# A change to a kernel

A Trainium2 kernel in raw Bass. Each change is traced through the code before it is run; then its result is given, and at the end why.

## The inputs

The reference program's inputs, by name, type and shape:

~~~text
x: float32 [1, 128, 256]
ctx_1024: float32 [1, 12544, 256]
mask_BxSxS2_bf0: bool [1, 128, 12544]
L0_xattn_Wq: float32 [256, 256]
L0_xattn_bq: float32 [256]
L0_xattn_Wk: float32 [256, 256]
L0_xattn_bk: float32 [256]
L0_xattn_Wv: float32 [256, 256]
L0_xattn_bv: float32 [256]
L0_attn_Wqvk: float32 [256, 768]
L0_attn_Wo: float32 [256, 256]
L0_ffn_w_gate: float32 [768, 256]
L0_ffn_w_up: float32 [768, 256]
L0_ffn_w_down: float32 [256, 768]
~~~

## The kernel

This version passes the check below. Parts that the changes do not touch are left out, as marked.

~~~python
import concourse.bass as bass
from concourse import mybir
from contextlib import ExitStack
H = 16
HD = 16
D = H * HD
Q = 128
SK = 12544
F = 768
P = 128
DC = D // P
KT = SK // P
T = 7
NB = KT // T
BK = T * P
HK = BK // 2
HT = H // DC
PR = H // 2
SLOTS = 3
STRIDE = SLOTS + 1
SR = 96
VW = HD + 1
VIA_ACT = (1, 3, 5, 7, 9, 11, 13, 15)
NA = len(VIA_ACT)
ND = H - NA
PIECES = 4
PIECE_AFTER = (9, 11, 13, 15)
BUFFER = [[(par * H + h) % 3 for h in range(H)] for par in range(2)]
UP = (6, 8)
GROUPS = [range(g + w * UP[0], g + UP[0] + w * UP[1]) for g in range(0, T * PR, sum(UP)) for w in range(2)]
UNITS = len(GROUPS)
SLOTS_P = 4
V_TILES = [range(t, min(t + 2, T)) for t in range(0, T, 2)]
NV = len(V_TILES)
PROJECTIONS = (("k", 0, 0), None, ("v", 0), None, ("k", 0, 1), None, ("v", 1), None,
               ("k", 1, 0), None, ("v", 2), None, ("k", 1, 1), None, ("v", 3), None)
ROOT_GUESS = 1597463007.0
LEAST = -3.0e38
MAGIC = 12582912.0
BIG = -float(2 ** 60)
BLOCK = 32
FT = F // P
FH = F // 2
LAG = H // 2
PREPARE_SLOTS = (5, 3)
WARM_FIRST = 14
WARM = (15, 13, 8, 10, 14, 18, 6, 2)
def perceiver_layer(nc: bass.Bass, x_d, ctx_d, maskn_d, maskt_d, wqn_d, wqr_d, bqn_d, bqr_d, wk_d, bk_d, wv_d, bv_d,
# ... lines 49 to 51 left out
    ALU, ACT, AX = mybir.AluOpType, mybir.ActivationFunctionType, mybir.AxisListType
    k_hi_d = nc.dram_tensor("k_hi_scratch", [NB, DC, P, BK], f32, kind="Internal").ap()
    k_lo_d = nc.dram_tensor("k_lo_scratch", [NB, DC, P, BK], f32, kind="Internal").ap()
    v_d = nc.dram_tensor("v_scratch", [NB, P, T * H * VW], f32, kind="Internal").ap()
    with ExitStack() as stack_of_contexts:
        enter = stack_of_contexts.enter_context
        def sb(name, shape, dt=f32):
            return enter(nc.sbuf_tensor(name, shape, dt))
        def sem(name):
            return enter(nc.semaphore(name))
        early = sb("early", [P, 2 * DC * BK + 2 * BK + 2 * T * H * VW])
        ctx_t = early[:, 0:DC * BK]
        staged = early[:, DC * BK:DC * BK + BK].bitcast(bf16).rearrange("p (b k) -> p b k", b=2)
        run_early = early[:, DC * BK + BK:2 * DC * BK].bitcast(bf16).rearrange("p (h k) -> p h k", h=2)
        o1 = 2 * DC * BK
        run_middle = early[:, o1:o1 + 2 * BK].bitcast(bf16).rearrange("p (h k) -> p h k", h=4)
        o2 = o1 + 2 * BK
        v_new = early[:, o2:o2 + 2 * T * H * VW].rearrange("p (b t h w) -> p b t h w", b=2, t=T, h=H)
        WN = 3 * DC * F
        w_raw = early[:, 0:WN]
        late = early[:, WN:WN + 4096]
        k_hi = sb("k_hi", [P, 2, DC, BK], f32r)
        k_lo = sb("k_lo", [P, DC, BK], f32r)
        k_stack = sb("k_stack", [P, 2, PR, BK], f32r)
        ctx_parts = k_stack[:, 1, :, :].rearrange("p (b c l) k -> p b c l k", b=2, c=2)
        ctx_hi, ctx_lo = ctx_parts[:, :, 0], ctx_parts[:, :, 1]
# ... lines 78 to 84 left out
        q_pad = sb("q_pad", [P, H, Q], f32r)
# ... lines 86 to 90 left out
        run_late = sb("run_late", [P, NA - 6, BK], bf16)
# ... lines 92 to 102 left out
        big_eye = sb("big_eye", [P, P], bf16)
# ... lines 104 to 107 left out
        mask_b = sb("mask_b", [P, 2, BK], bf16)
# ... lines 109 to 114 left out
        block_max = sb("block_max", [P, 2, H])
        row_max = sb("row_max", [P, H])
        peak = sb("peak", [P, 2])
# ... lines 118 to 124 left out
        ps_a = enter(nc.psum_tensor("ps_a", [P, 7, 512], f32))
        ps_k = enter(nc.psum_tensor("ps_k", [P, 512], f32))
        ps_v = ps_a[:, 6, :]
        UNIT_BANK = (0, UP[0] // 2)
# ... lines 129 to 135 left out
        ctx_in = sem("ctx_in")
        mask_in = [sem(f"mask_in{i}") for i in range(2)]
        mask_t_in = [sem(f"mask_t_in{i}") for i in range(2)]
        hi_stored = [[sem(f"hi_stored{i}{m}") for m in range(DC)] for i in range(2)]
        lo_stored = [sem(f"lo_stored{m}") for m in range(DC)]
# ... lines 141 to 145 left out
        ctx_hi_ready, ctx_split, w_split = sem("ctx_hi_ready"), sem("ctx_split"), sem("w_split")
        high_chunk, low_context = sem("high_chunk"), sem("low_context")
        max_copied, run_taken = sem("max_copied"), sem("run_taken")
        k_projected, v_projected, v_evacuated = (sem(n) for n in ("k_projected", "v_projected", "v_evacuated"))
        hi_ready, lo_ready = sem("hi_ready"), sem("lo_ready")
        max_scored, max_taken = sem("max_scored"), sem("max_taken")
        row_max_ready, max_rows_ready, max_rows_set = sem("row_max_ready"), sem("max_rows_ready"), sem("max_rows_set")
# ... lines 153 to 186 left out
        hidden_t = middle[:, 0:F].rearrange("p (t q) -> p t q", t=FT)
        def wq_rows(c, first, end):
            at, end = (c * PR + first) * P, (c * PR + end) * P
            return down_w[:, at:end] if at < FT * D else wq_rest[:, at - FT * D:end - FT * D]
        def scored_in(slot):
            return (1, slot + LAG) if slot < H - LAG else (0, slot - (H - LAG))
        def running(h):
            k = VIA_ACT.index(h)
            return run_early[:, k, :] if k < 2 else run_middle[:, k - 2, :] if k < 6 else run_late[:, k - 6, :]
        block = enter(nc.Block())
        @block.sync
        def _(sp):
            sp.dma_start(x0[:], x_d).then_inc(x_in, 16)
            sp.dma_start(ctx_t, ctx_d[0]).then_inc(ctx_in, 16)
            sp.dma_start(w_kv[:, 0:DC * D], wk_d.rearrange("p c n -> p (c n)")).then_inc(wkv_in, 16)
            sp.dma_start(w_kv[:, DC * D:], wv_d.rearrange("p c n -> p (c n)")).then_inc(wkv_in, 16)
# ... lines 203 to 213 left out
            for slot in range(STRIDE):
                sp.dma_start(bqr[slot::STRIDE, :], bqr_d[0:2 * HD, :]).then_inc(rows_in, 16)
                if slot:
                    sp.dma_start(row_mask[slot::STRIDE, 0:2], pairmask_d[0:2 * HD, :]).then_inc(rows_in, 16)
            sp.dma_start(row_mask[SLOTS::STRIDE, 2:4], pairmask_d[0:2 * HD, :]).then_inc(rows_in, 16)
            sp.dma_start(bv[:], bv_d).then_inc(bv_in, 16)
            sp.dma_start(wqvk[:], wqvk_d).then_inc(attn_w_in, 16)
            sp.dma_start(wo[:], wo_d).then_inc(attn_w_in, 16)
            def load(s, par):
                sp.wait_ge(ctx_split, s * PIECES)
                sp.dma_start(ctx_t, ctx_d[s]).then_inc(ctx_in, 16)
            def store(s, par):
                for m in range(DC):
                    sp.wait_ge(hi_ready, (s * DC + m + 1) * 2)
                    sp.dma_start(k_hi_d[s, m], k_hi[:, par, m, :].bitcast(f32)).then_inc(hi_stored[par][m], 16)
                    sp.wait_ge(lo_ready, (s * DC + m + 1) * 2)
                    sp.dma_start(k_lo_d[s, m], k_lo[:, m, :].bitcast(f32)).then_inc(lo_stored[m], 16)
                sp.wait_ge(v_evacuated, s * NV + NV)
                sp.dma_start(v_d[s], v_new[:, par].rearrange("p t h w -> p (t h w)")).then_inc(v_stored[par], 16)
            with sp.Fori(1, NB // 2) as i:
                load(i * 2, 0)
                store(i * 2 - 2, 0)
                load(i * 2 + 1, 1)
                store(i * 2 - 1, 1)
            def load_keys(b, par):
                for m in range(DC):
                    for slot in range(1, STRIDE):
                        src = (k_lo_d if slot == 2 else k_hi_d)[b, m]
                        sp.dma_start(k_stack[slot::STRIDE, par, m * PR // 2:(m + 1) * PR // 2, :].bitcast(f32),
                                     src.rearrange("(p r) k -> r p k", r=2 * HD)).then_inc(stack_in[par], 16)
            def load_values(b, par):
                sp.dma_start(v_in[:, par * T * H * VW:(par + 1) * T * H * VW], v_d[b]).then_inc(v_back[par], 16)
            def wait_keys_stored(b):
                for m in range(DC):
                    sp.wait_ge(hi_stored[b][m], 16)
                    sp.wait_ge(lo_stored[m], 16 * (b + 1))
            wait_keys_stored(0)
            load_keys(0, 0)
            store(NB - 2, 0)
            store(NB - 1, 1)
# ... lines 254 to 282 left out
        def _(pool):
# ... lines 284 to 288 left out
            for n, (fill, value) in enumerate(fills[:-2]):
                nc.gpsimd.memset(fill, value).then_inc(consts_set, 1)
                pool.wait_ge(consts_set, n + 1)
            def split_context(s, par, first):
                pool.wait_ge(ctx_hi_ready, s + 1)
                for n in range(PIECES):
                    if not first:
                        pool.wait_ge(run_taken, (s - 2) * NA + VIA_ACT.index(PIECE_AFTER[n]) + 1)
                    c, half = n // 2, slice(n % 2 * HK, (n % 2 + 1) * HK)
                    nc.gpsimd.tensor_tensor(ctx_lo[:, par, c, half], ctx_t[:, c * BK:(c + 1) * BK][:, half],
                                            ctx_hi[:, par, c, half].bitcast(f32), ALU.subtract).then_inc(ctx_split, 1)
            def load_rows(s, par, first):
                if not first:
                    pool.wait_ge(mask_in[par], (s - par) * 8)
                    pool.wait_ge(max_scored, (s - 1) * H)
                pool.dma_start(mask_b[:, par, :], maskn_d[s].bitcast(u8)).then_inc(mask_in[par], 16)
            pool.wait_ge(high_chunk, 1)
            nc.gpsimd.tensor_tensor(ctx_lo[:, 0, 0, :], ctx_t[:, 0:BK], ctx_hi[:, 0, 0, :].bitcast(f32),
                                    ALU.subtract).then_inc(ctx_split, PIECES)
            pool.wait_ge(ctx_split, PIECES)
            load_rows(0, 0, True)
            load_rows(1, 1, True)
# ... lines 311 to 326 left out
            with pool.Fori(1, NB // 2) as i:
# ... lines 328 to 330 left out
                load_rows(i * 2 + 1, 1, False)
            pool.wait_ge(v_projected, NB * NV)
            pool.wait_ge(ctx_split, NB * PIECES)
            nc.gpsimd.memset(k_stack[SR:SR + 1, 1, :, :].bitcast(f32), 1.0).then_inc(consts_set, 1)
            pool.wait_ge(max_scored, NB * H)
            for b in range(2):
                pool.wait_ge(mask_in[b], NB * 8)
                pool.dma_start(mask_b[:, b, :], maskt_d[b].bitcast(u8)).then_inc(mask_t_in[b], 16)
            with pool.Fori(1, NB // 2) as i:
                for par in range(2):
                    b = i * 2 + par
                    pool.wait_ge(mask_t_in[par], i * 16)
                    pool.wait_ge(scored, (b - 1) * UNITS)
                    pool.dma_start(mask_b[:, par, :], maskt_d[b].bitcast(u8)).then_inc(mask_t_in[par], 16)
        @block.scalar
        def _(act):
            def high_context(s, par):
                act.wait_ge(ctx_in, s * 16 + 16)
                nc.scalar.copy(ctx_hi[:, par].rearrange("p c k -> p (c k)"), ctx_t).then_inc(ctx_hi_ready, 1)
            act.wait_ge(ctx_in, 16)
            nc.scalar.copy(ctx_hi[:, 0, 0, :], ctx_t[:, 0:BK]).then_inc(high_chunk, 1)
            nc.scalar.copy(ctx_hi[:, 0, 1, :], ctx_t[:, BK:2 * BK]).then_inc(ctx_hi_ready, 1)
            act.wait_ge(wqn_in, 16)
            for rows, pairs in ((wq_rows(0, 0, PR), wqn[:, 0, :]), (wq_rows(1, 0, PR // 2), wqn[:, 1, 0:D // 2]),
                                (wq_rows(1, PR // 2, PR), wqn[:, 1, D // 2:])):
                nc.scalar.copy(rows.rearrange("p (n s) -> p n s", s=STRIDE),
                               pairs.unsqueeze(2).to_broadcast([P, pairs.shape[1], STRIDE])).then_inc(wq_spread, 1)
            act.wait_ge(bk_in, 16)
            act.wait_ge(consts_set, 5)
            def evacuate_keys(s, par, m, n, first):
                act.wait_ge(k_projected, (s * DC + m) * 2 + n + 1)
                if not first and n == 0:
                    act.wait_ge(hi_stored[par][m], (s - par) * 8)
                nc.scalar.activation(k_hi[:, par, m, n * HK:(n + 1) * HK], ps_k[:, 0:HK], ACT.Identity,
                                     bias=bk[:, m:m + 1]).then_inc(hi_ready, 1)
            def evacuate_values(s, par, k):
                act.wait_ge(v_projected, s * NV + k + 1)
                tiles = V_TILES[k]
                nc.scalar.copy(v_new[:, par, tiles[0]:tiles[-1] + 1, :, 0:HD],
                               ps_v[:, 0:len(tiles) * D].rearrange("p (t h d) -> p t h d", t=len(tiles), h=H)
                               ).then_inc(v_evacuated, 1)
            def copy_scores(s, par, h):
                k = VIA_ACT.index(h)
                act.wait_ge(max_scored, s * H + h + 1)
                scores = ps_a[:, 2 * BUFFER[par][h]:2 * BUFFER[par][h] + 2, 0:HK]
                if isinstance(s, int) and s == 0:
                    nc.scalar.copy(running(h).rearrange("p (n k) -> p n k", n=2), scores).then_inc(run_taken, 1)
                else:
                    act.wait_ge(run_taken, s * NA + k - 1)
                    nc.scalar.copy(staged[:, (par * NA + k) % 2, :].rearrange("p (n k) -> p n k", n=2),
                                   scores).then_inc(max_copied, 1)
            def evacuate(s, par, first, last=False):
                def prepare():
                    if not first:
                        act.wait_ge(max_scored, (s - 1) * H)
                    if not last:
                        if not (first and par == 0):
                            act.wait_ge(v_projected, s * NV)
                        high_context(s + 1, 1 - par)
                if not first:
                    prepare()
                    act.wait_ge(v_stored[par], (s - par) * 8)
                for slot, work in enumerate(PROJECTIONS):
                    if first and slot == PREPARE_SLOTS[par]:
                        prepare()
                    if work and work[0] == "v":
                        evacuate_values(s, par, work[1])
                    if work and work[0] == "k":
                        evacuate_keys(s, par, work[1], work[2], first)
                    of_last, h = scored_in(slot)
                    if h in VIA_ACT and not (of_last and first and par == 0):
                        copy_scores(s - of_last, (1 - par) if of_last else par, h)
# ... lines 403 to 409 left out
            for h in range(LAG, H):
                if h in VIA_ACT:
                    copy_scores(NB - 1, 1, h)
# ... lines 413 to 431 left out
            def copy_odd(g):
                act.wait_ge(probs_turned, g + 1)
                nc.scalar.copy(s_probs_t[:, 4 * g:4 * g + 4, :].rearrange("p h q -> p (h q)"),
                               turn_banks[g]).then_inc(odd_copied, 1)
# ... lines 436 to 466 left out
        def _(dve):
            steps = [0]
            def link(instruction):
                steps[0] += 1
                instruction.then_inc(dve_steps, 1)
                dve.wait_ge(dve_steps, steps[0])
            def layernorm(src):
                link(nc.vector.bn_stats(stats[:, 0:6], src))
                link(nc.vector.bn_aggr(stats[:, 8:10], stats[:, 0:6]))
                link(nc.vector.tensor_scalar(small[:, 0:1], stats[:, 9:10], 1e-5, None, ALU.add))
                nc.vector.tensor_scalar(small[:, 1:2], small[:, 0:1], -0.5, None, ALU.mult)
                link(nc.vector.tensor_scalar(small[:, 2:3].bitcast(i32), small[:, 0:1].bitcast(i32), -0.5, ROOT_GUESS,
                                             ALU.mult, ALU.add))
                for n in range(3):
                    y, better = small[:, 2 + n:3 + n], small[:, 3 + n:4 + n]
                    link(nc.vector.tensor_scalar(small[:, 6:7], y, y, small[:, 1:2], ALU.mult, ALU.mult))
                    link(nc.vector.tensor_scalar(better, small[:, 6:7], 1.5, y, ALU.add, ALU.mult))
                return nc.vector.tensor_scalar(xn[:], src, stats[:, 8:9], small[:, 5:6], ALU.subtract, ALU.mult)
            def copy_turned(nth, psum):
                dve.wait_ge(transposed, nth)
                nc.vector.tensor_copy(xt[:, :, :].rearrange("p c q -> p (c q)"), psum).then_inc(transposed_copied, 1)
# ... lines 488 to 501 left out
            def low_keys(s, par, m, n):
                half = slice(n * HK, (n + 1) * HK)
                dve.wait_ge(hi_ready, (s * DC + m) * 2 + n + 1)
                if n == 0 and not (isinstance(s, int) and s == 0):
                    dve.wait_ge(lo_stored[m], s * 16)
                nc.vector.scalar_tensor_tensor(k_lo[:, m, half], ps_k[:, 0:HK], bk[:, m:m + 1],
                                               k_hi[:, par, m, half].bitcast(f32), ALU.add,
                                               ALU.subtract).then_inc(lo_ready, 1)
# ... lines 510 to 539 left out
            def maximum(s, par, h):
                if h in VIA_ACT:
                    k = VIA_ACT.index(h)
                    if not (isinstance(s, int) and s == 0):
                        dve.wait_ge(max_copied, (s - 1) * NA + k + 1)
                        nc.vector.tensor_tensor(running(h), running(h), staged[:, (par * NA + k) % 2, :],
                                                ALU.max).then_inc(run_taken, 1)
                else:
                    taken = h - sum(a < h for a in VIA_ACT)
                    dve.wait_ge(max_scored, s * H + h + 1)
                    nc.vector.tensor_reduce(block_max[:, par, taken:taken + 1], ps_a[:, 2 * BUFFER[par][h]:2 * BUFFER[par][h] + 2, 0:HK],
                                            AX.XY, ALU.max).then_inc(max_taken, 1)
                if h == H - 1:
                    dve.wait_ge(max_taken, s * ND + ND)
                    nc.vector.tensor_tensor(row_max[:, 0:ND], row_max[:, 0:ND], block_max[:, par, 0:ND],
                                            ALU.max).then_inc(row_max_ready, 1)
                    dve.wait_ge(row_max_ready, s + 1)
                    dve.wait_ge(run_taken, s * NA + NA)
            def step(s, par, slots=range(H)):
                for slot in slots:
                    work = PROJECTIONS[slot]
                    of_last, h = scored_in(slot)
                    maximum(s - of_last, (1 - par) if of_last else par, h)
                    if work and work[0] == "k":
                        low_keys(s, par, work[1], work[2])
            step(0, 0, range(H - LAG, H))
# ... lines 566 to 569 left out
            for h in range(LAG, H):
                maximum(NB - 1, 1, h)
            for tiles, at in ((run_early, ND), (run_middle, ND + 2), (run_late[:, :, :], ND + 6)):
                width = BK // 2
                while width >= BK // 8:
                    link(nc.vector.tensor_tensor(tiles[:, :, 0:width], tiles[:, :, 0:width], tiles[:, :, width:2 * width],
                                                 ALU.max))
                    width //= 2
                link(nc.vector.tensor_reduce(row_max[:, at:at + tiles.shape[1]], tiles[:, :, 0:2 * width], AX.X, ALU.max))
            nc.vector.tensor_scalar(neg_max[:], row_max[:], -1.0, None, ALU.mult).then_inc(row_max_ready, 1)
            dve.wait_ge(max_rows_ready, 2)
            dve.wait_ge(q_spread, 8)
# ... lines 582 to 616 left out
            def copy_even(g):
                dve.wait_ge(probs_turned, g + 1)
                nc.vector.tensor_copy(s_probs_t[:, 4 * g:4 * g + 4, :].rearrange("p h q -> p (h q)"),
                                      turn_banks[g]).then_inc(even_copied, 1)
# ... lines 621 to 643 left out
            def ask_peak(views):
                for n, view in enumerate(views):
                    last = nc.vector.tensor_reduce(peak[:, n:n + 1], view, AX.X, ALU.max, apply_absolute_value=True)
                last.then_inc(peak_ready, 1)
            def scales(nth, count, at):
                dve.wait_ge(peak_spread, nth)
                link(nc.vector.tensor_reduce(small[:, at:at + 1], ps_x[:, 0:count * P], AX.X, ALU.max))
                link(nc.vector.tensor_scalar(small[:, at:at + 1], small[:, at:at + 1], 1.0 / 32767.0, 1e-12,
                                             ALU.mult, ALU.max))
                return nc.vector.reciprocal(small[:, at + 1:at + 2], small[:, at:at + 1])
            def round_up_to_magic(dst, src, at):
                link(nc.vector.tensor_scalar(dst, src, small[:, at + 1:at + 2], MAGIC, ALU.mult, ALU.add))
                return nc.vector.tensor_scalar(dst, dst, MAGIC + 32767.0, MAGIC - 32768.0, ALU.min, ALU.max)
# ... lines 657 to 698 left out
        def _(pe):
            part_pairs = ((w_hi, ctx_hi), (w_hi, ctx_lo), (w_lo, ctx_hi))
            terms = [(w, part, c) for w, part in part_pairs for c in range(DC)]
            def project_keys(s, par, m, n):
                if not (isinstance(s, int) and s == 0 and m == 0 and n == 0):
                    pe.wait_ge(lo_ready, (s * DC + m) * 2 + n)
                for k, (w, part, c) in enumerate(terms):
                    last = nc.tensor.matmul(ps_k[:, 0:HK], w[:, 0, c, m * P:(m + 1) * P],
                                            part[:, par, c, n * HK:(n + 1) * HK], start=(k == 0), stop=(k == len(terms) - 1))
                last.then_inc(k_projected, 1)
            def project_values(s, par, k):
                if not (isinstance(s, int) and s == 0 and k == 0):
                    pe.wait_ge(v_evacuated, s * NV + k)
                for n, t in enumerate(V_TILES[k]):
                    for j, (w, part, c) in enumerate(terms):
                        last = nc.tensor.matmul(ps_v[:, n * D:(n + 1) * D], part[:, par, c, t * P:(t + 1) * P],
                                                w[:, 1, c, :], start=(j == 0), stop=(j == len(terms) - 1))
                last.then_inc(v_projected, 1)
            def project(s, par, slot):
                work = PROJECTIONS[slot]
                if work is None:
                    return
                if work[0] == "k":
                    project_keys(s, par, *work[1:])
                else:
                    project_values(s, par, work[1])
            def score_for_max(s, par, h, masked):
                m = h // HT
                if h % HT == 0:
                    pe.wait_ge(hi_ready, (s * DC + m + 1) * 2)
                if h == 0 and masked:
                    pe.wait_ge(mask_in[par], (s - par) * 8 + 16)
                pair = BUFFER[par][h]
                earlier = [a for a in range(h) if BUFFER[par][a] == pair]
                before = earlier[-1] if earlier else max(a for a in range(H) if BUFFER[1 - par][a] == pair)
                back = 0 if earlier else 1
                if not (isinstance(s, int) and s == 0 and back):
                    if before in VIA_ACT and isinstance(s, int) and s - back == 0:
                        pe.wait_ge(run_taken, VIA_ACT.index(before) + 1)
                    elif before in VIA_ACT:
                        pe.wait_ge(max_copied, (s - back - 1) * NA + VIA_ACT.index(before) + 1)
                    else:
                        rank = before - sum(a < before for a in VIA_ACT)
                        pe.wait_ge(max_taken, (s - back) * ND + rank + 1)
                for n in range(2):
                    out = ps_a[:, 2 * pair + n, 0:HK]
                    last = nc.tensor.matmul(out, q_pad[:, h, :], k_hi[:, par, m, n * HK:(n + 1) * HK],
                                            start=True, stop=not masked)
                    if masked:
                        last = nc.tensor.matmul(out, big_eye[:], mask_b[:, par, n * HK:(n + 1) * HK], start=False, stop=True)
                last.then_inc(max_scored, 1)
            def keep_clock(bank, count):
                for _ in range(count):
                    nc.tensor.matmul(bank, zeros_b[:, 0:P], zeros_b[:], start=True, stop=True)
# ... lines 753 to 766 left out
            pe.wait_ge(w_split, 1)
            pe.wait_ge(ctx_split, PIECES)
            pe.wait_ge(low_context, 1)
            for slot in range(H - LAG):
# ... lines 771 to 781 left out
            def attend(masked):
                pe.wait_ge(q_ready, 1)
                pe.wait_ge(q_copied, 1)
                def slots(s, par, which):
                    for slot in which:
                        project(s, par, slot)
                        of_last, h = scored_in(slot)
                        score_for_max(s - of_last, (1 - par) if of_last else par, h, masked)
                def step(s, par):
                    pe.wait_ge(ctx_split, (s + 1) * PIECES)
                    slots(s, par, range(H))
                slots(0, 0, range(H - LAG, H))
# ... lines 794 to 797 left out
                for h in range(LAG, H):
                    score_for_max(NB - 1, 1, h, masked)
                pe.wait_ge(row_max_ready, NB + 1)
                columns = [h for h in range(H) if h not in VIA_ACT] + list(VIA_ACT)
                for h in range(H):
                    last = nc.tensor.matmul(ps_a[SR:SR + 1, h // 4, (h % 4) * Q:(h % 4 + 1) * Q], neg_max[:, columns.index(h):columns.index(h) + 1], eye_b[:],
                                            start=True, stop=True)
                    if h % HT == HT - 1:
                        last.then_inc(max_rows_ready, 1)
                pe.wait_ge(lo_ready, NB * DC * 2)
                nc.tensor.matmul(attended, zeros_b[:, 0:P], zeros_b[:], start=True, stop=True,
                                 skip_group_check=True).then_inc(prob_slots_free, SLOTS_P)
                pe.wait_ge(max_rows_set, 2)
                pe.wait_ge(v_evacuated, NB * NV)
# ... lines 812 to 826 left out
                def add_up(b_par, u, slot):
                    for k in range(2 * len(GROUPS[u])):
                        t, h = divmod(2 * GROUPS[u][0] + k, H)
                        j, c = h % 4, h // 4
                        last = nc.tensor.matmul(attended[32 * j:32 * j + VW, c * Q:(c + 1) * Q], v_ring[:, b_par, t, h, :],
                                                probs[slot][:, k * Q:(k + 1) * Q], start=False, stop=False,
                                                skip_group_check=True)
                    last.then_inc(prob_slots_free, 1)
                def arrive(b, par):
                    pe.wait_ge(stack_in[par], (b - par) * 48 + 96)
                    if masked:
                        pe.wait_ge(mask_t_in[par], (b - par) * 8 + 16)
# ... lines 839 to 868 left out
            def turn_rows(nth):
                pe.wait_ge(normed, nth)
                for c in range(DC):
                    last = nc.tensor.transpose(ps_k[:, c * Q:(c + 1) * Q], xn[:, c * P:(c + 1) * P], eye[:])
                last.then_inc(transposed, 1)
                pe.wait_ge(transposed_copied, nth)
# ... lines 875 to 877 left out
            def project_rows(out, at):
                for c in range(DC):
                    last = nc.tensor.matmul(out, wqvk[:, c, at:at + P], xt[:, c, :], start=(c == 0), stop=(c == DC - 1))
                return last
# ... lines 882 to 899 left out
            def turn_probs(g):
                pe.wait_ge(self_exp, g + 1)
                for k in range(4):
                    last = nc.tensor.transpose(turn_banks[g][:, k * P:(k + 1) * P], s_probs[:, 4 * g + k, :], eye[:])
                last.then_inc(probs_turned, 1)
            def attend_self(g):
                pe.wait_ge(odd_copied if g % 2 else even_copied, g // 2 + 1)
                for k in range(4):
                    h = 4 * g + k
                    last = nc.tensor.matmul(ps_x[:, h * VW:(h + 1) * VW], s_probs_t[:, h, :], v2_sb[:, h, :],
                                            start=True, stop=True, skip_group_check=True)
                return last
# ... lines 912 to 927 left out
            def spread_peaks(nth, count):
                pe.wait_ge(peak_ready, nth)
                for n in range(count):
                    last = nc.tensor.matmul(ps_x[:, n * P:(n + 1) * P], peak[:, n:n + 1].to_broadcast([P, P]), eye[:],
                                            start=True, stop=True)
                last.then_inc(peak_spread, 1)
# ... lines 934 to 964 left out
def kernel(x, ctx_1024, mask_BxSxS2_bf0, L0_xattn_Wq, L0_xattn_bq, L0_xattn_Wk, L0_xattn_bk, L0_xattn_Wv, L0_xattn_bv,
# ... lines 966 to 969 left out
    def chunks(w):
        return np.ascontiguousarray(np.asarray(w).reshape(-1, P, np.asarray(w).shape[1]).transpose(1, 0, 2))
    def squares(w):
        n_out, n_in = np.asarray(w).shape
        w = np.asarray(w).reshape(n_out // 32, 32, n_in // P, P // 32, 32)
        return w.transpose(3, 1, 2, 0, 4).reshape(P, n_in // P * n_out)
    def words(a):
        return np.ascontiguousarray(a).view(np.int32)
    mask = np.asarray(mask_BxSxS2_bf0)[0].view(np.uint8)
    wq_t = chunks(np.asarray(L0_xattn_Wq).T)
    rows = np.arange(P)
# ... lines 981 to 1005 left out
    for name, a in arrays.items():
        a = np.ascontiguousarray(a)
        inputs[f"in_{name}"] = a
        args.append(nc.dram_tensor(f"in_{name}", a.shape, mybir.dt.from_np(a.dtype), kind="ExternalInput").ap())
    out = nc.dram_tensor("out", (Q, D), mybir.dt.float32, kind="ExternalOutput").ap()
# ... lines 1011 to 1014 left out
~~~

## The check

Each version is built for the chip and then run in the instruction-level simulator with its race detector on. The run must end, and the outputs must be finite and agree with the reference within bounds. A version can fail by a data race, a semaphore race, a deadlock, NaN or inf, wrong values, a read of memory that it has not written, or a refusal by the build. The simulator fills memory that was never written with NaN and refuses most reads of bytes that still belong to an earlier tile.

## Change 1, to the kernel above

~~~diff
--- before.py
+++ after.py
@@ -20,12 +20,9 @@
 STRIDE = SLOTS + 1
 SR = 96
 VW = HD + 1
-VIA_ACT = (1, 3, 5, 7, 9, 11, 13, 15)
-NA = len(VIA_ACT)
-ND = H - NA
+TILE_ROWS = P // 4
+NG = H // 2
 PIECES = 4
-PIECE_AFTER = (9, 11, 13, 15)
-BUFFER = [[(par * H + h) % 3 for h in range(H)] for par in range(2)]
 UP = (6, 8)
 GROUPS = [range(g + w * UP[0], g + UP[0] + w * UP[1]) for g in range(0, T * PR, sum(UP)) for w in range(2)]
 UNITS = len(GROUPS)
@@ -41,7 +38,7 @@
 BLOCK = 32
 FT = F // P
 FH = F // 2
-LAG = H // 2
+LAG = NG // 2
 PREPARE_SLOTS = (5, 3)
 WARM_FIRST = 14
 WARM = (15, 13, 8, 10, 14, 18, 6, 2)
@@ -59,13 +56,11 @@
             return enter(nc.sbuf_tensor(name, shape, dt))
         def sem(name):
             return enter(nc.semaphore(name))
-        early = sb("early", [P, 2 * DC * BK + 2 * BK + 2 * T * H * VW])
+        early = sb("early", [P, 2 * DC * BK + 3 * BK + 2 * T * H * VW])
         ctx_t = early[:, 0:DC * BK]
-        staged = early[:, DC * BK:DC * BK + BK].bitcast(bf16).rearrange("p (b k) -> p b k", b=2)
-        run_early = early[:, DC * BK + BK:2 * DC * BK].bitcast(bf16).rearrange("p (h k) -> p h k", h=2)
-        o1 = 2 * DC * BK
-        run_middle = early[:, o1:o1 + 2 * BK].bitcast(bf16).rearrange("p (h k) -> p h k", h=4)
-        o2 = o1 + 2 * BK
+        staged = early[:, DC * BK:DC * BK + BK].bitcast(bf16).rearrange("p (b h k) -> p b h k", b=2, h=2)
+        running_at, o2 = DC * BK + BK, DC * BK + BK + H * HK // 2
+        running = early[:, running_at:o2].bitcast(bf16).rearrange("p (h k) -> p h k", h=H)
         v_new = early[:, o2:o2 + 2 * T * H * VW].rearrange("p (b t h w) -> p b t h w", b=2, t=T, h=H)
         WN = 3 * DC * F
         w_raw = early[:, 0:WN]
@@ -88,7 +83,6 @@
         wqn = sb("wqn", [P, DC, D])
         w_hi = sb("w_hi", [P, 2, DC, D], f32r)
         w_lo = sb("w_lo", [P, 2, DC, D], f32r)
-        run_late = sb("run_late", [P, NA - 6, BK], bf16)
         wqvk = sb("wqvk", [P, DC, 3 * D])
         wo = sb("wo", [P, DC, D])
         bqn = sb("bqn", [P, DC])
@@ -114,6 +108,7 @@
         xt = sb("xt", [P, DC, Q])
         block_max = sb("block_max", [P, 2, H])
         row_max = sb("row_max", [P, H])
+        run_max = sb("run_max", [P, H])
         peak = sb("peak", [P, 2])
         stats = sb("stats", [P, 24])
         small = sb("small", [P, 16])
@@ -188,11 +183,18 @@
         def wq_rows(c, first, end):
             at, end = (c * PR + first) * P, (c * PR + end) * P
             return down_w[:, at:end] if at < FT * D else wq_rest[:, at - FT * D:end - FT * D]
+        def group_heads(u):
+            m, e, n = u // 4, u // 2 % 2, u % 2
+            rows = ((2, 3), (0, 1)) if n == 0 else ((0, 1), (2, 3))
+            return [[(j, m * HT + 2 * j + e) for j in part] for part in rows]
+        def copied_rows(u):
+            return running[:, 2 * (u ^ 1):2 * (u ^ 1) + 2, :]
+        def pair_scores(u, w):
+            bank = w * (2 + 2 * (u % 2))
+            return ps_a[:, bank:bank + 2, 0:HK]
         def scored_in(slot):
-            return (1, slot + LAG) if slot < H - LAG else (0, slot - (H - LAG))
-        def running(h):
-            k = VIA_ACT.index(h)
-            return run_early[:, k, :] if k < 2 else run_middle[:, k - 2, :] if k < 6 else run_late[:, k - 6, :]
+            u = slot // 2
+            return (1, u + LAG) if u < LAG else (0, u - LAG)
         block = enter(nc.Block())
         @block.sync
         def _(sp):
@@ -219,22 +221,24 @@
             sp.dma_start(bv[:], bv_d).then_inc(bv_in, 16)
             sp.dma_start(wqvk[:], wqvk_d).then_inc(attn_w_in, 16)
             sp.dma_start(wo[:], wo_d).then_inc(attn_w_in, 16)
-            def load(s, par):
+            def load(s):
                 sp.wait_ge(ctx_split, s * PIECES)
                 sp.dma_start(ctx_t, ctx_d[s]).then_inc(ctx_in, 16)
-            def store(s, par):
-                for m in range(DC):
-                    sp.wait_ge(hi_ready, (s * DC + m + 1) * 2)
-                    sp.dma_start(k_hi_d[s, m], k_hi[:, par, m, :].bitcast(f32)).then_inc(hi_stored[par][m], 16)
-                    sp.wait_ge(lo_ready, (s * DC + m + 1) * 2)
-                    sp.dma_start(k_lo_d[s, m], k_lo[:, m, :].bitcast(f32)).then_inc(lo_stored[m], 16)
+            def store_keys(s, par, m):
+                sp.wait_ge(hi_ready, (s * DC + m + 1) * 2)
+                sp.dma_start(k_hi_d[s, m], k_hi[:, par, m, :].bitcast(f32)).then_inc(hi_stored[par][m], 16)
+                sp.wait_ge(lo_ready, (s * DC + m + 1) * 2)
+                sp.dma_start(k_lo_d[s, m], k_lo[:, m, :].bitcast(f32)).then_inc(lo_stored[m], 16)
+            def store_values(s, par):
                 sp.wait_ge(v_evacuated, s * NV + NV)
                 sp.dma_start(v_d[s], v_new[:, par].rearrange("p t h w -> p (t h w)")).then_inc(v_stored[par], 16)
             with sp.Fori(1, NB // 2) as i:
-                load(i * 2, 0)
-                store(i * 2 - 2, 0)
-                load(i * 2 + 1, 1)
-                store(i * 2 - 1, 1)
+                for par in range(2):
+                    s = i * 2 - 2 + par
+                    store_keys(s, par, 0)
+                    load(s + 2)
+                    store_keys(s, par, 1)
+                    store_values(s, par)
             def load_keys(b, par):
                 for m in range(DC):
                     for slot in range(1, STRIDE):
@@ -249,8 +253,10 @@
                     sp.wait_ge(lo_stored[m], 16 * (b + 1))
             wait_keys_stored(0)
             load_keys(0, 0)
-            store(NB - 2, 0)
-            store(NB - 1, 1)
+            for par in range(2):
+                for m in range(DC):
+                    store_keys(NB - 2 + par, par, m)
+                store_values(NB - 2 + par, par)
             sp.wait_ge(w_split, 1)
             sp.wait_ge(q_spread, 8)
             sp.wait_ge(v_stored[0], 16)
@@ -290,17 +296,17 @@
                 nc.gpsimd.memset(fill, value).then_inc(consts_set, 1)
                 pool.wait_ge(consts_set, n + 1)
             def split_context(s, par, first):
-                pool.wait_ge(ctx_hi_ready, s + 1)
                 for n in range(PIECES):
+                    pool.wait_ge(ctx_hi_ready, s * PIECES + n + 1)
                     if not first:
-                        pool.wait_ge(run_taken, (s - 2) * NA + VIA_ACT.index(PIECE_AFTER[n]) + 1)
+                        pool.wait_ge(run_taken, (s - 2) * NG + LAG + n + 1)
                     c, half = n // 2, slice(n % 2 * HK, (n % 2 + 1) * HK)
                     nc.gpsimd.tensor_tensor(ctx_lo[:, par, c, half], ctx_t[:, c * BK:(c + 1) * BK][:, half],
                                             ctx_hi[:, par, c, half].bitcast(f32), ALU.subtract).then_inc(ctx_split, 1)
             def load_rows(s, par, first):
                 if not first:
                     pool.wait_ge(mask_in[par], (s - par) * 8)
-                    pool.wait_ge(max_scored, (s - 1) * H)
+                    pool.wait_ge(max_scored, (s - 1) * NG)
                 pool.dma_start(mask_b[:, par, :], maskn_d[s].bitcast(u8)).then_inc(mask_in[par], 16)
             pool.wait_ge(high_chunk, 1)
             nc.gpsimd.tensor_tensor(ctx_lo[:, 0, 0, :], ctx_t[:, 0:BK], ctx_hi[:, 0, 0, :].bitcast(f32),
@@ -332,7 +338,7 @@
             pool.wait_ge(v_projected, NB * NV)
             pool.wait_ge(ctx_split, NB * PIECES)
             nc.gpsimd.memset(k_stack[SR:SR + 1, 1, :, :].bitcast(f32), 1.0).then_inc(consts_set, 1)
-            pool.wait_ge(max_scored, NB * H)
+            pool.wait_ge(max_scored, NB * NG)
             for b in range(2):
                 pool.wait_ge(mask_in[b], NB * 8)
                 pool.dma_start(mask_b[:, b, :], maskt_d[b].bitcast(u8)).then_inc(mask_t_in[b], 16)
@@ -346,10 +352,14 @@
         def _(act):
             def high_context(s, par):
                 act.wait_ge(ctx_in, s * 16 + 16)
-                nc.scalar.copy(ctx_hi[:, par].rearrange("p c k -> p (c k)"), ctx_t).then_inc(ctx_hi_ready, 1)
+                nc.scalar.copy(ctx_hi[:, par].rearrange("p c k -> p (c k)"), ctx_t).then_inc(ctx_hi_ready, PIECES)
+            def high_piece(s, par, n):
+                c, half = n // 2, slice(n % 2 * HK, (n % 2 + 1) * HK)
+                act.wait_ge(ctx_in, s * 16 + 16)
+                nc.scalar.copy(ctx_hi[:, par, c, half], ctx_t[:, c * BK:(c + 1) * BK][:, half]).then_inc(ctx_hi_ready, 1)
             act.wait_ge(ctx_in, 16)
             nc.scalar.copy(ctx_hi[:, 0, 0, :], ctx_t[:, 0:BK]).then_inc(high_chunk, 1)
-            nc.scalar.copy(ctx_hi[:, 0, 1, :], ctx_t[:, BK:2 * BK]).then_inc(ctx_hi_ready, 1)
+            nc.scalar.copy(ctx_hi[:, 0, 1, :], ctx_t[:, BK:2 * BK]).then_inc(ctx_hi_ready, PIECES)
             act.wait_ge(wqn_in, 16)
             for rows, pairs in ((wq_rows(0, 0, PR), wqn[:, 0, :]), (wq_rows(1, 0, PR // 2), wqn[:, 1, 0:D // 2]),
                                 (wq_rows(1, PR // 2, PR), wqn[:, 1, D // 2:])):
@@ -369,37 +379,35 @@
                 nc.scalar.copy(v_new[:, par, tiles[0]:tiles[-1] + 1, :, 0:HD],
                                ps_v[:, 0:len(tiles) * D].rearrange("p (t h d) -> p t h d", t=len(tiles), h=H)
                                ).then_inc(v_evacuated, 1)
-            def copy_scores(s, par, h):
-                k = VIA_ACT.index(h)
-                act.wait_ge(max_scored, s * H + h + 1)
-                scores = ps_a[:, 2 * BUFFER[par][h]:2 * BUFFER[par][h] + 2, 0:HK]
+            def copy_scores(s, par, u):
+                act.wait_ge(max_scored, s * NG + u + 1)
                 if isinstance(s, int) and s == 0:
-                    nc.scalar.copy(running(h).rearrange("p (n k) -> p n k", n=2), scores).then_inc(run_taken, 1)
+                    nc.scalar.copy(copied_rows(u), pair_scores(u, 0)).then_inc(run_taken, 1)
                 else:
-                    act.wait_ge(run_taken, s * NA + k - 1)
-                    nc.scalar.copy(staged[:, (par * NA + k) % 2, :].rearrange("p (n k) -> p n k", n=2),
-                                   scores).then_inc(max_copied, 1)
+                    act.wait_ge(run_taken, s * NG + u - 1)
+                    nc.scalar.copy(staged[:, u % 2], pair_scores(u, 0)).then_inc(max_copied, 1)
             def evacuate(s, par, first, last=False):
-                def prepare():
-                    if not first:
-                        act.wait_ge(max_scored, (s - 1) * H)
-                    if not last:
-                        if not (first and par == 0):
-                            act.wait_ge(v_projected, s * NV)
-                        high_context(s + 1, 1 - par)
                 if not first:
-                    prepare()
+                    act.wait_ge(max_scored, (s - 1) * NG)
                     act.wait_ge(v_stored[par], (s - par) * 8)
                 for slot, work in enumerate(PROJECTIONS):
                     if first and slot == PREPARE_SLOTS[par]:
-                        prepare()
-                    if work and work[0] == "v":
+                        if par == 1:
+                            act.wait_ge(v_projected, s * NV)
+                        high_context(s + 1, 1 - par)
+                    if slot % 2:
+                        continue
+                    if work[0] == "v":
                         evacuate_values(s, par, work[1])
-                    if work and work[0] == "k":
+                    else:
                         evacuate_keys(s, par, work[1], work[2], first)
-                    of_last, h = scored_in(slot)
-                    if h in VIA_ACT and not (of_last and first and par == 0):
-                        copy_scores(s - of_last, (1 - par) if of_last else par, h)
+                    of_last, u = scored_in(slot)
+                    if not (of_last and first and par == 0):
+                        copy_scores(s - of_last, (1 - par) if of_last else par, u)
+                    if not first and not last and slot < 2 * PIECES:
+                        if slot == 0:
+                            act.wait_ge(v_projected, s * NV)
+                        high_piece(s + 1, 1 - par, slot // 2)
             evacuate(0, 0, True)
             evacuate(1, 1, True)
             with act.Fori(1, NB // 2 - 1) as i:
@@ -407,9 +415,8 @@
                 evacuate(i * 2 + 1, 1, False)
             evacuate(NB - 2, 0, False)
             evacuate(NB - 1, 1, False, last=True)
-            for h in range(LAG, H):
-                if h in VIA_ACT:
-                    copy_scores(NB - 1, 1, h)
+            for u in range(LAG, NG):
+                copy_scores(NB - 1, 1, u)
             act.wait_ge(max_rows_ready, 1)
             act.wait_ge(q_spread, 8)
             nc.scalar.mul(q_stack[SR:SR + 1, 0:PR // 2, :, :].rearrange("p a b q -> p (a b q)"),
@@ -537,45 +544,38 @@
             nc.vector.scalar_tensor_tensor(qr, ps_a[:, 2:4, :].rearrange("p a (b q) -> p (a b) q", q=Q), HD ** -0.5,
                                            bqr[:].unsqueeze(2).to_broadcast([P, PR, Q]), ALU.mult,
                                            ALU.add).then_inc(q_copied, 1)
-            def maximum(s, par, h):
-                if h in VIA_ACT:
-                    k = VIA_ACT.index(h)
-                    if not (isinstance(s, int) and s == 0):
-                        dve.wait_ge(max_copied, (s - 1) * NA + k + 1)
-                        nc.vector.tensor_tensor(running(h), running(h), staged[:, (par * NA + k) % 2, :],
-                                                ALU.max).then_inc(run_taken, 1)
-                else:
-                    taken = h - sum(a < h for a in VIA_ACT)
-                    dve.wait_ge(max_scored, s * H + h + 1)
-                    nc.vector.tensor_reduce(block_max[:, par, taken:taken + 1], ps_a[:, 2 * BUFFER[par][h]:2 * BUFFER[par][h] + 2, 0:HK],
-                                            AX.XY, ALU.max).then_inc(max_taken, 1)
-                if h == H - 1:
-                    dve.wait_ge(max_taken, s * ND + ND)
-                    nc.vector.tensor_tensor(row_max[:, 0:ND], row_max[:, 0:ND], block_max[:, par, 0:ND],
-                                            ALU.max).then_inc(row_max_ready, 1)
+            def maximum(s, par, u):
+                dve.wait_ge(max_scored, s * NG + u + 1)
+                nc.vector.tensor_reduce(block_max[:, par, 2 * u:2 * u + 2], pair_scores(u, 1), AX.X, ALU.max).then_inc(max_taken, 1)
+                if not (isinstance(s, int) and s == 0):
+                    dve.wait_ge(max_copied, (s - 1) * NG + u + 1)
+                    nc.vector.tensor_tensor(copied_rows(u), copied_rows(u), staged[:, u % 2], ALU.max).then_inc(run_taken, 1)
+                if u == NG - 1:
+                    dve.wait_ge(max_taken, s * NG + NG)
+                    nc.vector.tensor_tensor(row_max[:], row_max[:], block_max[:, par, :], ALU.max).then_inc(row_max_ready, 1)
                     dve.wait_ge(row_max_ready, s + 1)
-                    dve.wait_ge(run_taken, s * NA + NA)
-            def step(s, par, slots=range(H)):
+                    dve.wait_ge(run_taken, s * NG + NG)
+            def step(s, par, slots=range(0, H, 2)):
                 for slot in slots:
                     work = PROJECTIONS[slot]
-                    of_last, h = scored_in(slot)
-                    maximum(s - of_last, (1 - par) if of_last else par, h)
-                    if work and work[0] == "k":
+                    if work[0] == "k":
                         low_keys(s, par, work[1], work[2])
-            step(0, 0, range(H - LAG, H))
+                    of_last, u = scored_in(slot)
+                    maximum(s - of_last, (1 - par) if of_last else par, u)
+            step(0, 0, range(H - 2 * LAG, H, 2))
             step(1, 1)
             with dve.Fori(1, NB // 2) as i:
                 step(i * 2, 0)
                 step(i * 2 + 1, 1)
-            for h in range(LAG, H):
-                maximum(NB - 1, 1, h)
-            for tiles, at in ((run_early, ND), (run_middle, ND + 2), (run_late[:, :, :], ND + 6)):
-                width = BK // 2
-                while width >= BK // 8:
-                    link(nc.vector.tensor_tensor(tiles[:, :, 0:width], tiles[:, :, 0:width], tiles[:, :, width:2 * width],
-                                                 ALU.max))
-                    width //= 2
-                link(nc.vector.tensor_reduce(row_max[:, at:at + tiles.shape[1]], tiles[:, :, 0:2 * width], AX.X, ALU.max))
+            for u in range(LAG, NG):
+                maximum(NB - 1, 1, u)
+            width = HK // 2
+            while width >= HK // 8:
+                link(nc.vector.tensor_tensor(running[:, :, 0:width], running[:, :, 0:width], running[:, :, width:2 * width],
+                                             ALU.max))
+                width //= 2
+            link(nc.vector.tensor_reduce(run_max[:], running[:, :, 0:2 * width], AX.X, ALU.max))
+            link(nc.vector.tensor_tensor(row_max[:], row_max[:], run_max[:], ALU.max))
             nc.vector.tensor_scalar(neg_max[:], row_max[:], -1.0, None, ALU.mult).then_inc(row_max_ready, 1)
             dve.wait_ge(max_rows_ready, 2)
             dve.wait_ge(q_spread, 8)
@@ -722,30 +722,31 @@
                     project_keys(s, par, *work[1:])
                 else:
                     project_values(s, par, work[1])
-            def score_for_max(s, par, h, masked):
-                m = h // HT
-                if h % HT == 0:
+            def score_for_max(s, par, u, masked):
+                m, n = u // 4, u % 2
+                if u % LAG == 0:
                     pe.wait_ge(hi_ready, (s * DC + m + 1) * 2)
-                if h == 0 and masked:
+                if u == 0 and masked:
                     pe.wait_ge(mask_in[par], (s - par) * 8 + 16)
-                pair = BUFFER[par][h]
-                earlier = [a for a in range(h) if BUFFER[par][a] == pair]
-                before = earlier[-1] if earlier else max(a for a in range(H) if BUFFER[1 - par][a] == pair)
-                back = 0 if earlier else 1
-                if not (isinstance(s, int) and s == 0 and back):
-                    if before in VIA_ACT and isinstance(s, int) and s - back == 0:
-                        pe.wait_ge(run_taken, VIA_ACT.index(before) + 1)
-                    elif before in VIA_ACT:
-                        pe.wait_ge(max_copied, (s - back - 1) * NA + VIA_ACT.index(before) + 1)
-                    else:
-                        rank = before - sum(a < before for a in VIA_ACT)
-                        pe.wait_ge(max_taken, (s - back) * ND + rank + 1)
-                for n in range(2):
-                    out = ps_a[:, 2 * pair + n, 0:HK]
-                    last = nc.tensor.matmul(out, q_pad[:, h, :], k_hi[:, par, m, n * HK:(n + 1) * HK],
-                                            start=True, stop=not masked)
-                    if masked:
-                        last = nc.tensor.matmul(out, big_eye[:], mask_b[:, par, n * HK:(n + 1) * HK], start=False, stop=True)
+                opening = isinstance(s, int) and s * NG + u - 1 < NG
+                if opening and s * NG + u > 0:
+                    pe.wait_ge(run_taken, s * NG + u)
+                if not opening:
+                    pe.wait_ge(max_copied, (s - 1) * NG + u)
+                if not (opening and s * NG + u < 2):
+                    pe.wait_ge(max_taken, s * NG + u - 1)
+                keys = slice(n * HK, (n + 1) * HK)
+                outs = []
+                for w, part in enumerate(group_heads(u)):
+                    for at, (j, head) in enumerate(part):
+                        rows = slice(j * TILE_ROWS, (j + 1) * TILE_ROWS)
+                        outs.append(pair_scores(u, w)[:, at, :])
+                        last = nc.tensor.matmul(outs[-1], q_pad[rows, head, :], k_hi[rows, par, m, keys],
+                                                start=True, stop=not masked, skip_group_check=True)
+                if masked:
+                    for out in outs:
+                        last = nc.tensor.matmul(out, big_eye[:], mask_b[:, par, keys], start=False, stop=True,
+                                                skip_group_check=True)
                 last.then_inc(max_scored, 1)
             def keep_clock(bank, count):
                 for _ in range(count):
@@ -767,7 +768,7 @@
             pe.wait_ge(w_split, 1)
             pe.wait_ge(ctx_split, PIECES)
             pe.wait_ge(low_context, 1)
-            for slot in range(H - LAG):
+            for slot in range(H - 2 * LAG):
                 project(0, 0, slot)
             pe.wait_ge(wq_spread, 3)
             for a in range(PR):
@@ -785,20 +786,20 @@
                 def slots(s, par, which):
                     for slot in which:
                         project(s, par, slot)
-                        of_last, h = scored_in(slot)
-                        score_for_max(s - of_last, (1 - par) if of_last else par, h, masked)
+                        of_last, u = scored_in(slot)
+                        score_for_max(s - of_last, (1 - par) if of_last else par, u, masked)
                 def step(s, par):
                     pe.wait_ge(ctx_split, (s + 1) * PIECES)
-                    slots(s, par, range(H))
-                slots(0, 0, range(H - LAG, H))
+                    slots(s, par, range(0, H, 2))
+                slots(0, 0, range(H - 2 * LAG, H, 2))
                 step(1, 1)
                 with pe.Fori(1, NB // 2) as i:
                     step(i * 2, 0)
                     step(i * 2 + 1, 1)
-                for h in range(LAG, H):
-                    score_for_max(NB - 1, 1, h, masked)
+                for u in range(LAG, NG):
+                    score_for_max(NB - 1, 1, u, masked)
                 pe.wait_ge(row_max_ready, NB + 1)
-                columns = [h for h in range(H) if h not in VIA_ACT] + list(VIA_ACT)
+                columns = [head for u in range(NG) for _, head in group_heads(u)[1]]
                 for h in range(H):
                     last = nc.tensor.matmul(ps_a[SR:SR + 1, h // 4, (h % 4) * Q:(h % 4 + 1) * Q], neg_max[:, columns.index(h):columns.index(h) + 1], eye_b[:],
                                             start=True, stop=True)
~~~

### Trace

1. The hunks, in the diff's order.
- Constants: VIA_ACT, NA, ND, PIECE_AFTER and BUFFER go; TILE_ROWS=32, NG=8 and LAG=4 come.
- `early`: `staged` is [P,2,2,448] and `running` [P,16,448] bf16; `run_late` goes and `run_max` comes.
- Helpers: `group_heads`, `copied_rows`, `pair_scores`, `scored_in` by unit.
- sync: `load(s+2)` sits between the two key stores.
- gpsimd: `split_context` waits per piece; `max_scored` counts NG per block.
- scalar: `ctx_hi_ready` counts 4 per block; `high_piece`; `copy_scores` per unit.
- vector: `maximum` per unit, final fold, `run_max`.
- tensor: 32-row score matmuls into four banks, new waits, `columns`.

2. Space and layout. `running_at` = 1792+896 = 2688 and `o2` = 2688+16·224 = 6272. `v_new` takes 3808 words, ending at 10080; the declaration gives 3584+2688+3808 = 10080. `early` grows 896 words (3584 B), `run_late` frees 2·896·2 = 3584 B, and `run_max` adds 64 B. Net growth is 64 B per partition. `staged` has 896 words = 1792 bf16 = 2·2·448.

3. Do `w_raw` (0..4608) and `late` (4608..8704) overwrite live `running`? They also covered run_early, run_middle and v_new before. Now `running` fills 2688..6272. The loads that fill them and their waits are left out, so no fault can be shown here. The printed `row_max_ready` total is still NB+1, so a wait on it keeps its meaning.

4. Mapping of heads. Unit 0 (m=0,e=0,n=0) gives w=0 rows 2,3 = heads 4,6, and w=1 rows 0,1 = heads 0,2. Unit 1 gives w=0 heads 0,2 and w=1 heads 4,6, on the second key half. `copied_rows(0)` is rows 2..3, and `columns` puts heads 4,6 at 2,3. `block_max` 0..1 is heads 0,2, and `copied_rows(1)` is rows 0..1, heads 0,2. So each column gets one half by reduction and the other by copying. Unit 7 (m=1,e=1,n=1): w=1 heads 13,15 at columns 14,15; unit 6 copies the same heads to rows 14..15. All 16 rows are written by block 0's copies before any maximum reads them.

5. Does contracting 32 rows lose anything? Head m·8+2j+e has 16 dimensions at rows 32j+16e within chunk m. This agrees with the 32-row pair grouping in `load_keys`, `"(p r) k -> r p k", r=2 * HD`. The fill of `q_pad` is left out; the earlier full contraction needed zeros outside the head, so the pair's other head adds nothing. Starts 0, 32, 64 and 96 are the row tiles the Trainium skill's TensorE page allows.

6. Could two row tiles write one bank at once? Unit 0 writes banks 0,1 (rows 2,3) and 2,3 (rows 0,1); unit 1 writes 0,1 and 4,5. Inside a unit all four banks differ. The mask matmul into bank 0 uses all four row groups, including the tile that wrote the bank, so it is not a disjoint tile beside it. The Trainium skill's TensorE page also says matmuls start and complete in program order. Across units, banks 0,1 change row tile, but a copy is awaited between. Banks 6 and 7 stay with ps_v and ps_k. Each `start=True` clears its own bank only.

7. PE reuse waits. For s=0,u=1: `run_taken` ≥1, no `max_taken`. s=0,u=2: `run_taken` ≥2, `max_taken` ≥1. s=1,u=0: still opening (8+0-1=7<8), so `run_taken` ≥8 and `max_taken` ≥7. s=1,u=1: `max_copied` ≥1 and `max_taken` ≥8. s=13,u=7: `max_copied` ≥103 covers block 13 unit 6 (96+6+1), and `max_taken` ≥110 covers unit 5. In the loop `opening` is False; its smallest block is 1 at u=4, where `max_copied` ≥4 is right.

8. Is `run_taken` a semaphore race, with ACT giving the first 8 and DVE the rest? DVE's first increment needs `max_copied` ≥1, hence ACT's copy of (1,0), hence `max_scored` ≥9, hence PE's `run_taken` ≥8. All eight ACT increments come first. Pool's waits for s=2 are 5..8, met by ACT; for s=3, 13..16, met by DVE units 4..7 of block 1.

9. `staged` reuse: `run_taken` ≥ s·8+u-1 is exactly the count left by unit u-2. At s=1,u=0 it asks 7, with nothing staged earlier. `running` updates one block later are held by `run_taken, s * NG + NG` on DVE.

10. `ctx_hi_ready`: block 0 gives 4, `high_context(1)` 8, `high_context(2)` 12, then one per piece. Pool asks s·4+n+1: 5..8 at s=1, 13 first at s=3. `ctx_hi` overwrite: slot 0 of evacuate(s) waits `v_projected, s * NV`, so block s-1, which used the same half, is projected; the removed `prepare()` loses neither this wait nor `max_scored`. `ctx_lo` follows through `ctx_hi_ready`.

11. Can the moved load deadlock? SP does keys(0,0), load(2) at `ctx_split` ≥8, keys(0,1), values 0. Split 1 needs only `high_context(1)` at ACT slot 5. In a middle step s, load(s+2) needs split(s+1): pieces at ACT slots 0,2,4,6 and `run_taken` (s-1)·8+8, which DVE gives at slot 6. Key m=1 work at slot 8 needs stores of block s-1 or older, queued earlier on SP. The last load is 13, at i=6. `ctx_t` is reloaded only after Pool's last piece, which follows ACT's copies.

12. Slot order: PE slot 4 needs `lo_ready` from DVE slot 0, now issued before that slot's maximum. PE slot 8 scores u=0 with `hi_ready` from ACT slots 0 and 4. No cycle appears. Block 0 starts at slot 8 on DVE and PE, as 16-2·4.

13. Final fold: widths 224, 112, 56, then 28; the reduction reads 0:56, each step linked. `run_max` is written before it is read. `row_max` now accumulates all 16 columns; its initial fill is left out and cannot name the removed ND, so no unwritten read is shown.

14. Weighing: no printed line gives a fault. The riskiest access is the 32-row score matmuls reusing banks 0,1 from different row tiles, closed by `pe.wait_ge(max_copied, (s - 1) * NG + u)` and the opening `run_taken` wait. The remaining doubt is the left-out aliasing of `early` and the fill of `row_max`. The forecast is a pass.

Verdict before the run: it passes the check (chance of passing: 77 in 100).

### Result

The version passed the check.

## Why change 1 passed

A near version failed with a data race:

~~~text
PsumBankConflict: PSUM bank conflict (core 0): PE WRITE(ps_a) and the earlier DVE READ(ps_a) both use PSUM bank 2, partitions 0-31, and nothing orders them: the earlier instruction is DVE instruction #66 and engine PE is only synchronized with DVE instructions through #64.
Prior Instruction I-1203 : DVE TensorReduce wait:S[max_scored]>=R[DVE_tmp_1200] out=[dt.float32@block_max_set+30:[[32, 128], [1, 2]]] in=[dt.float32@ps_a_set+1024:[[3584, 128], [512, 2], [1, 448]]] op=AluOpType.max axis=AxisListType.X  update:S[max_taken]++1
[cut]
~~~

From that version to this one (the hunks that bear on the fault; 2 others are left out):

~~~diff
--- before.py
+++ after.py
@@ -24,5 +24,4 @@
 NG = H // 2
 PIECES = 4
-PAIRS = [[[(par * 2 * NG + 2 * u + w) % 3 for w in range(2)] for u in range(NG)] for par in range(2)]
 UP = (6, 8)
 GROUPS = [range(g + w * UP[0], g + UP[0] + w * UP[1]) for g in range(0, T * PR, sum(UP)) for w in range(2)]
@@ -191,6 +190,7 @@
         def copied_rows(u):
             return running[:, 2 * (u ^ 1):2 * (u ^ 1) + 2, :]
-        def pair_scores(par, u, w):
-            return ps_a[:, 2 * PAIRS[par][u][w]:2 * PAIRS[par][u][w] + 2, 0:HK]
+        def pair_scores(u, w):
+            bank = w * (2 + 2 * (u % 2))
+            return ps_a[:, bank:bank + 2, 0:HK]
         def scored_in(slot):
             u = slot // 2
@@ -547,5 +547,5 @@
             def maximum(s, par, u):
                 dve.wait_ge(max_scored, s * NG + u + 1)
-                nc.vector.tensor_reduce(block_max[:, par, 2 * u:2 * u + 2], pair_scores(par, u, 1), AX.X, ALU.max).then_inc(max_taken, 1)
+                nc.vector.tensor_reduce(block_max[:, par, 2 * u:2 * u + 2], pair_scores(u, 1), AX.X, ALU.max).then_inc(max_taken, 1)
                 if not (isinstance(s, int) and s == 0):
                     dve.wait_ge(max_copied, (s - 1) * NG + u + 1)
~~~

The weak place is the step from an odd block's last unit to the next block's unit 0. Before unit u the tensor engine waits only `pe.wait_ge(max_taken, s * NG + u - 1)`, which covers the reduction two units back, so the newest reduction may still be reading. The line that makes this enough is `bank = w * (2 + 2 * (u % 2))`. Reduced scores alternate between banks 2,3 and 4,5, and NG = 8 is even, so unit 7 uses 4,5 and the next unit 0 uses 2,3. Banks 0,1 are rewritten every unit, but the copy one unit back is awaited.

The near version rotated pairs with `(par * 2 * NG + 2 * u + w) % 3`. At par 1, u 7, w 1 that is 31 % 3 = 1; at par 0, u 0, w 1 it is 1 again, because 32 is not a multiple of 3. `block_max_set+30` is 16 + 14, the par 1, unit 7 reduction, and `ps_a_set+1024` is bank 2. The write is likely unit 0 of block 2, where the wait asks for 15 while that reduction is the 16th. The bank rule comes from the message, and the Trainium skill's PSUM page states it too.

On a chip. No chip run of this version is shown, and a pass in the simulator leaves that open.

The trace in hindsight. The forecast was right. Step 7 decided most of it: its waits recount correctly, `max_taken` ≥7 at s=1, u=0 and ≥110 at s=13, u=7. The trace is incomplete, though: step 6 lists banks 2,3 and 4,5, but no step joins them to the two-unit lag of `max_taken` or carries unit 7 into the next block's unit 0, where the near version broke. Step 14 names banks 0,1 as riskiest instead. Steps 3, 5 and 13 rested partly on left-out lines (the aliasing of `early`, the fill of `q_pad`, the fill of `row_max`); the pass settles those for the simulator only.

To carry over. When PSUM buffers rotate and a wait trails by a fixed number of units, check that the rotation period divides the units in one loop trip.
